# A change to a kernel

A Trainium2 kernel in raw Bass for eight cores. Each change is traced through the code before it is run; then its result is given, and at the end why.

## The inputs

From the reference program:

~~~python
kernel_name = 'mk_flamingo_gated_d1_seqx_r4_4ce9b4'
~~~

The reference program's inputs, by name, type and shape, before any split over the cores:

~~~text
x: float32 [4, 512, 512]
ctx_2048: float32 [4, 512, 512]
g_xattn: float32 [1]
g_ffn: float32 [1]
L0_ffn_w_gate: float32 [2048, 512]
L0_ffn_w_up: float32 [2048, 512]
L0_ffn_w_down: float32 [512, 2048]
~~~

## The kernel

This version passes the check below. Parts that the changes do not touch are left out, as marked.

~~~python
from contextlib import ExitStack
import concourse.bass as bass
from concourse import mybir
F32 = mybir.dt.float32
F32R = mybir.dt.float32r
BF16 = mybir.dt.bfloat16
I32 = mybir.dt.int32
I16 = mybir.dt.int16
ALU = mybir.AluOpType
ACT = mybir.ActivationFunctionType
AX_X = mybir.AxisListType.X
CORES = 8
P = 128
ROUND = 12582912.0
E4M3_STEP = 2.0 ** 20
E4M3_LEAST = 1.5 * 2.0 ** 14
# ... lines 17 to 26 stand in the diff
    KB = D // P
    QUARTERS, _, QW = w_gate.shape
    FF = QUARTERS * QW * P // D
    OB = FF // P
    NM = 3
    TOK = T * P
    GROUPS = OB // 4
    SEQ = T * GROUPS
    AHEAD = 3
    assert (T, D, KB, FF, QUARTERS) == (2, 512, 4, 2048, 4)
    EPS_LN = 1e-5
    C1 = float(D) ** -0.5
    C2 = float(FF) ** -0.5
    es = ExitStack()
    with es:
        def sb(name, shape, dt=F32):
            return es.enter_context(nc.sbuf_tensor(name, shape, dt))
        def sem(name):
            return es.enter_context(nc.semaphore(name))
# ... lines 46 to 48 left out
        x_sb = sb("x_sb", [P, T, D])
        x_c = sb("x_c", [P, T, D])
        stage = sb("stage", [P, T * FF])
        ctx_sb = sb("ctx_sb", [P, KB * D])
        a_sb = sb("a_sb", [P, 2, 512])
        ctx_w = sb("ctx_w", [P, KB * D], BF16)
# ... lines 55 to 58 left out
        had = sb("had", [P, P])
        ident = sb("ident", [P, P])
# ... lines 61 to 65 left out
        def col(k):
            n_cols[0] += k
            return cols[:, n_cols[0] - k:n_cols[0]]
        def blocks(ap):
            return ap.rearrange("p (k n) -> p k n", n=P)
        def tiles(ap, n):
            return ap.rearrange("p (t n) -> p t n", t=n)
        XW = T * D
        xv, xw = stage[:, 0:XW], stage[:, XW:2 * XW].bitcast(BF16)[:, 0:XW]
        xT = tiles(stage[:, 3 * XW:4 * XW], T)
        xdiag = blocks(ternary[:, 2, 0:2 * T * KB * P].bitcast(F32))
        silu_sb = tiles(stage[:, :], SEQ)
        codes = a_sb
        part = tiles(raw[:, 0, 0:T * FF], T)
        z = tiles(raw[:, 0, T * FF:2 * T * FF], T)
        zqT = tiles(raw[:, 1, 0:T * FF // 2].bitcast(BF16), T)
# ... lines 82 to 88 stand in the diff
        xam, xsafe, xrec, xscale, xdq = [col(T * KB) for _ in range(5)]
        cmax = col(1)
        cdiag, csafe, crec, cscale, cdq = [col(KB * KB) for _ in range(5)]
        wpart, wsum, wscale, winv = col(NM * QUARTERS), col(NM), col(NM), col(NM)
        am1, least1, step1, sq1, s1g = col(T), col(T), col(T), col(T), col(T)
        kg, ku, kd, zs, zs127 = col(1), col(1), col(1), col(T), col(T)
        am2 = col(2 * T)
        tm2, rec2, sq2, s2f = [col(T) for _ in range(4)]
        bank = [es.enter_context(nc.psum_tensor(f"bank{i}", [P, 512], F32)) for i in range(8)]
# ... lines 98 to 117 stand in the diff
        ternary_done = [[sem(f"ternary{m}_{k}_done") for k in range(QUARTERS)] for m in range(NM)]
        (st2_done, mv2_done, var2_done, rstd2_done, floor2_done, xc1tr_done, h2hi_done, h2lo_done, rot_done, am1_done, least1_done, step1_done,
         sq1_done, code0_made, yq_done, yqtr_done, xqT_done, kg_done, s1g_done) = [sem(n) for n in (
             "st2_done mv2_done var2_done rstd2_done floor2_done xc1tr_done h2hi_done h2lo_done rot_done am1_done least1_done step1_done "
             "sq1_done code0_made yq_done yqtr_done xqT_done kg_done s1g_done").split()]
        (gate_done, silu_done, up_done, a_done, atr_done, hi_done, lo_done, y_done, ysb_done, pair_done, cross_done, z_pool, z_dve, mag_done,
         kud_done, zs_done, am2_done, tm2_done, rec2_done, sq2_done, s2_done, zr_dve, zr_act, zr_pool, zcode_done, ztr_done, zqT_act, zqT_dve,
         down_done, final_done) = [sem(n) for n in (
             "gate_done silu_done up_done a_done atr_done hi_done lo_done y_done ysb_done pair_done cross_done z_pool z_dve mag_done "
             "kud_done zs_done am2_done tm2_done rec2_done sq2_done s2_done zr_dve zr_act zr_pool zcode_done ztr_done zqT_act zqT_dve "
             "down_done final_done").split()]
        def quarter(t, m, k):
            return t[:, m, QW * k:QW * (k + 1)]
        def spread(ap):
            return ap.unsqueeze(2).to_broadcast([P, ap.shape[1], P])
# ... lines 133 to 146 stand in the diff
                  + [("z", n) for n in Z_ORDER[GROUPS:]] + [("down", n) for n in range(1, len(DOWN))])
        RING = [s for s in ORDER if s[0] in ("gate", "up", "turn", "z")]
        YRING = [s for s in ORDER if s[0] in ("had", "down")]
        def ring_bank(kind, n):
# ... lines 151 to 160 stand in the diff
            t, g = turn(n)
            engine.wait_ge(z_pool if t < T - 1 else z_dve, 2 + 2 * (g % 2))
        def over_part(n):
# ... lines 164 to 177 left out
        def read_out(kind, n):
            if kind == "gate":
                return silu_done, n + 1
            if kind == "up":
                return a_done, n + 1
            if kind == "turn":
                return lo_done, n + 1
# ... lines 185 to 219 stand in the diff
                    w = quarter(raw, m, k)
                    pool.tensor_scalar(quarter(quotient, m, k), w, winv[:, m:m + 1], 0.0, ALU.mult, ALU.add).then_inc(rounded["gpsimd"][m], 1)
            def rsqrt2(t):
                pool.wait_ge(var2_done, t + 1)
                pool.tensor_tensor(rstd2[:, t:t + 1], var2[:, t:t + 1], minus_half[:, t:t + 1], ALU.pow).then_inc(rstd2_done, 1)
# ... lines 225 to 236 left out
            def round_z(n):
                t, g = turn(n)
                if z_rounder(n)[0] == "pool":
                    own = slice(512 * g, 512 * (g + 1))
                    pool.wait_ge(sq2_done, t + 1)
                    last_bit_made(pool, n)
                    pool.tensor_scalar(over_part(n), z[:, t, own], sq2[:, t:t + 1], ROUND, ALU.mult, ALU.add).then_inc(zr_pool, 1)
            def last_bits(t):
                for g in (0, 2, 1, 3):
# ... lines 246 to 256 stand in the diff
        def _(act):
            act.dma_start(ident[:, :], identity).then_inc(ident_loaded, 16)
            act.dma_start(had[:, :], hadamard).then_inc(had_loaded, 16)
            act.dma_start(g_in[0:1, :], gates).then_inc(g_loaded, 16)
            def w_abs(m, k):
                act.wait_ge(w_loaded[m][k], 16)
                act.activation(quarter(ternary, m, k), quarter(raw, m, k), ACT.Abs,
                               accum_out=wpart[:, QUARTERS * m + k:QUARTERS * m + k + 1]).then_inc(wabs_done, 1)
            def w_round(m, k):
                if ROUNDED_BY[m][k] == "scalar":
                    act.wait_ge(winv_done, m + 1)
                    act.activation(quarter(quotient, m, k), quarter(raw, m, k), ACT.Copy, scale=winv[:, m:m + 1]).then_inc(rounded["scalar"][m], 1)
            def keep_xT(t):
# ... lines 270 to 291 stand in the diff
                        last = act.activation(ctx_sb[:, at:at + P], ctx_sb[:, at:at + P], ACT.Copy,
                                              scale=cdq[:, KB * k + n:KB * k + n + 1])
                    last.then_inc(cdq_act, 1)
            def high_h2(t):
                act.wait_ge(xc1tr_done, t + 1)
                act.activation(hi[:, t, :], bank[1 + t][:, :], ACT.Copy).then_inc(h2hi_done, 1)
# ... lines 298 to 330 left out
            def round_z(n):
                t, g = turn(n)
                if z_rounder(n)[0] == "act":
# ... lines 334 to 336 left out
                    if t < T - 1:
                        act.activation(over_part(n), z[:, t, own], ACT.Copy, scale=sq2[:, t:t + 1], bias=ROUND).then_inc(zr_act, 1)
                    else:
                        act.activation(rounded_z(n), z[:, t, own], ACT.Copy, scale=sq2[:, t:t + 1]).then_inc(zr_act, 1)
            act.wait_ge(powers_made, 1)
            act.activation(silu_warm, minus_half[:, 0:1], ACT.Silu)
            act.wait_ge(ident_loaded, 16)
# ... lines 344 to 390 stand in the diff
                    if n == 4:
                        w_round(2, 2)
                    if n == 5:
                        magnitude(0, 0, 2)
                        w_round(2, 3)
# ... lines 396 to 415 left out
        def _(dve):
            dve.memset(ones[:, :], 1.0).then_inc(ones_made, 1)
            dve.memset(cam[:, KB * KB:], 0.0).then_inc(ones_made, 1)
            def statistics(t, of, st, mv, st_done, mv_done):
                dve.bn_stats(st[:, 6 * t:6 * t + 6], of).then_inc(st_done, 1)
                dve.wait_ge(st_done, t + 1)
                dve.bn_aggr(mv[:, 2 * t:2 * t + 2], st[:, 6 * t:6 * t + 6]).then_inc(mv_done, 1)
            def ctx_maximum(k):
# ... lines 424 to 438 stand in the diff
                dve.wait_ge(xam_done, t + 1)
                dve.wait_ge(rstd1_done, t + 1)
# ... lines 441 to 472 stand in the diff
            def x_reciprocal(t):
# ... lines 474 to 500 stand in the diff
            dve.reciprocal(crec, csafe).then_inc(crec_done, 1)
# ... lines 502 to 531 stand in the diff
            def w_mean(m):
                one = slice(m, m + 1)
                dve.wait_ge(wsum_done, m + 1)
                dve.tensor_scalar(wscale[:, one], wsum[:, one], 1.0 / (FF * D), 1e-5, ALU.mult, ALU.max).then_inc(wscale_done, 1)
# ... lines 536 to 540 left out
            def w_round(m, k):
                dve.wait_ge(winv_done, m + 1)
                dve.tensor_scalar(quarter(quotient, m, k), quarter(raw, m, k), winv[:, m:m + 1], None, ALU.mult).then_inc(rounded["vector"][m], 1)
            def w_clamp(m, k):
                if ROUNDED_BY[m][k] == "vector":
                    w_round(m, k)
                dve.wait_ge(*rounded_by(m, k))
                dve.tensor_scalar(quarter(ternary, m, k), quarter(quotient, m, k), 1.0, -1.0, ALU.min, ALU.max).then_inc(ternary_done[m][k], 1)
            def first_sum(t):
                dve.wait_ge(attn_done, t + 1)
                dve.scalar_tensor_tensor(x_c[:, t, :], bank[3 + t][:, :], tg[:, 0:1], x_c[:, t, :], ALU.mult,
# ... lines 552 to 558 stand in the diff
                dve.wait_ge(mv2_done, t + 1)
                dve.tensor_scalar(var2[:, t:t + 1], mv2[:, 2 * t + 1:2 * t + 2], EPS_LN, None, ALU.add).then_inc(var2_done, 1)
            def least_maximum(t):
                dve.wait_ge(rstd2_done, t + 1)
                dve.tensor_scalar(floor2[:, t:t + 1], var2[:, t:t + 1], rstd2[:, t:t + 1], 1e-5 / C1, ALU.mult, ALU.mult).then_inc(floor2_done, 1)
            def low_h2(t):
                dve.wait_ge(h2hi_done, t + 1)
                dve.tensor_tensor(lo[:, t, :], bank[1 + t][:, :], hi[:, t, :].bitcast(F32), ALU.subtract).then_inc(h2lo_done, 1)
            def row_scale(t):
                one = slice(t, t + 1)
                dve.wait_ge(rot_done, t + 1)
                dve.tensor_reduce(am1[:, one], bank[5 + t][:, 1:D], AX_X, ALU.max, apply_absolute_value=True).then_inc(am1_done, 1)
                dve.wait_ge(am1_done, t + 1)
                dve.wait_ge(floor2_done, t + 1)
                dve.tensor_scalar(least1[:, one], am1[:, one], floor2[:, one], 1.0 / 127.0, ALU.max, ALU.mult).then_inc(least1_done, 1)
                dve.wait_ge(least1_done, t + 1)
                dve.reciprocal(sq1[:, one], least1[:, one]).then_inc(sq1_done, 1)
                dve.tensor_scalar(step1[:, one], least1[:, one], rstd2[:, one], None, ALU.mult).then_inc(step1_done, 1)
# ... lines 577 to 593 left out
            def pair(s):
                t, g = turn(s)
                half = paired if t == 0 else part[:, t, 1024 * (g // 2):1024 * (g // 2 + 1)]
                if s == 3:
                    dve.wait_ge(cross_done, 4)
                even, odd = y_sb[:, s // 2 % 2, :], y_bank("had", s)[:, :]
                dve.wait_ge(ysb_done, s // 2 + 1)
                dve.wait_ge(y_done, s + 1)
                dve.tensor_tensor(half[:, 0:512], even, odd, ALU.add).then_inc(pair_done, 1)
                dve.tensor_tensor(half[:, 512:1024], even, odd, ALU.subtract).then_inc(pair_done, 1)
# ... lines 604 to 633 left out
            def keep_zqT(n):
                if z_keeper(n)[0] == "dve":
                    t, g = turn(n)
                    dve.wait_ge(ztr_done, Z_ORDER.index(n) + 1)
# ... lines 638 to 644 stand in the diff
                if first == 0:
# ... lines 646 to 715 stand in the diff
            second_maximum(1, 0, 2)
            second_scale(1)
            for n in Z_ORDER[GROUPS:]:
                round_z(n)
                z_codes(n)
            for n in Z_ORDER[GROUPS:]:
# ... lines 722 to 728 stand in the diff
            pe.wait_ge(ident_loaded, 16)
            pe.wait_ge(cam_done, KB)
            pe.transpose(tiny_camT, cam[:, :], ident[:, :]).then_inc(camT_done, 1)
            pe.wait_ge(cdiag_done, 1)
            pe.matmul(tiny_cmax, ones[:, :], cdiag, start=True, stop=True).then_inc(cspread_done, 1)
# ... lines 734 to 736 left out
            def keep_warm(n):
                for _ in range(n):
                    pe.matmul(bank[7][:, 0:P], ident[:, :], ident[:, :], start=True, stop=True)
            def four_transposes(dst, src):
                for k in range(KB):
                    last = pe.transpose(dst[:, P * k:P * (k + 1)], src[:, P * k:P * (k + 1)], ident[:, :])
                return last
# ... lines 744 to 750 stand in the diff
            def transpose_x(t):
                pe.wait_ge(xq_done, t + 1)
                pe.wait_ge(xdiag_done, t + 1)
                for k in range(KB):
                    at = D * t + P * k
                    last = pe.matmul(bank[1 + t][:, P * k:P * (k + 1)], xv[:, at:at + P], xdiag[:, KB * t + k, :], start=True, stop=True)
                last.then_inc(xtr_done, 1)
            def attend(t, k):
                pe.wait_ge(*dequantised(k))
                pe.wait_ge(xT_done, t + 1)
                last = pe.matmul(bank[3 + t][:, :], xT[:, t, P * k:P * (k + 1)], ctx_sb[:, D * k:D * (k + 1)],
# ... lines 762 to 772 stand in the diff
                pe.matmul(dst, hi[:, s, P * i:P * (i + 1)], had_w[:, window:window + n, :], start=first, stop=False)
                return pe.matmul(dst, lo[:, s, P * i:P * (i + 1)], had_w[:, window:window + n, :], start=False, stop=last)
            def rotate(t):
# ... lines 776 to 784 left out
            def transpose_x1(t):
                pe.wait_ge(xc1_done, t + 1)
                four_transposes(bank[1 + t], x_c[:, t, :]).then_inc(xc1tr_done, 1)
            def transpose_codes(t):
                pe.wait_ge(code0_made, 1)
# ... lines 790 to 797 stand in the diff
            def ring_free(kind, n):
                at = RING.index((kind, n))
                if at >= 4:
                    pe.wait_ge(*read_out(*RING[at - 4]))
            def y_free(kind, n):
                at = YRING.index((kind, n))
# ... lines 804 to 847 left out
            def down(step):
                t, first, size = DOWN[step]
                y_free("down", step)
                for n in Z_ORDER[GROUPS * t:GROUPS * (t + 1)]:
                    pe.wait_ge(ternary_done[2][n % GROUPS], 1)
                    pe.wait_ge(*read_out("z", n))
                    for o in range(4 * (n % GROUPS), 4 * (n % GROUPS) + 4):
                        at = D * o + first
                        last = pe.matmul(y_bank("down", step)[:, 0:size], zqT[:, t, P * o:P * (o + 1)], ternary[:, 2, at:at + size],
                                         start=(o == 0), stop=(o == OB - 1))
                last.then_inc(down_done, 1)
            for kind, n in ORDER:
                if kind == "gate":
# ... lines 861 to 866 stand in the diff
                if kind == "turn":
                    transpose_a(n)
                if kind == "had":
# ... lines 870 to 876 left out
def kernel(x, ctx_2048, g_xattn, g_ffn, L0_ffn_w_gate, L0_ffn_w_up, L0_ffn_w_down):
# ... lines 878 to 880 left out
    B, S, D = x.shape
    FF = L0_ffn_w_gate.shape[0]
    halves = CORES // B
    T = S // halves // P
# ... lines 885 to 896 left out
        b, half = core // halves, core % halves
        rows = np.asarray(x)[b, half * T * P:(half + 1) * T * P]
        own = {"x": rows.reshape(T, P, D), "ctx_t": np.asarray(ctx_2048)[b].T.reshape(D // P, P, S)}
# ... lines 900 to 908 left out
~~~

## The check

Each version is built for the chip and then run in the instruction-level simulator with its race detector on. The run must end, and the outputs must be finite and agree with the reference within bounds. A version can fail by a data race, a semaphore race, a deadlock, NaN or inf, wrong values, a read of memory that it has not written, or a refusal by the build. The simulator fills memory that was never written with NaN and refuses most reads of bytes that still belong to an earlier tile.

## Change 1, to the kernel above

~~~diff
--- before.py
+++ after.py
@@ -17,10 +17,12 @@
 E4M3_MAX = 448.0
 SIGNS = (1, 1, 1, 1, -1, -1, 1, -1, 1, -1)
 WINDOW = (0, 6, 2, 3)
-ROUNDED_BY = (("vector", "vector", "vector", "vector"),
-              ("scalar", "scalar", "vector", "scalar"),
-              ("gpsimd", "gpsimd", "scalar", "scalar"))
-SUMMED_BY_VECTOR = ((0, 2), (0, 3), (2, 2))
+CTX_SCALED_BY = ("act", "pool", "act", "pool")
+CTX_RESTORED_BY = ("pool", "act", "pool", "dve")
+ROUNDED_BY = (("vector", "gpsimd", "scalar", "gpsimd"),
+              ("vector", "scalar", "gpsimd", "vector"),
+              ("gpsimd", "gpsimd", "gpsimd", "gpsimd"))
+SUMMED_BY_VECTOR = ((1, 1), (1, 3))
 def gated_cross_block(nc, x, ctx_t, gates, w_gate, w_up, w_down, hadamard, identity, out):
     T = x.shape[0]
     D = x.shape[2]
@@ -82,7 +84,7 @@
         y_sb = tiles(raw[:, 1, 2048:2048 + 2 * 512], 2)
         mag = tiles(raw[:, 1, 3072:3072 + T * FF], T)
         paired = raw[:, 1, 3072 + T * FF:4096 + T * FF]
-        st1, mv1, var1, rstd1 = col(6 * T), col(2 * T), col(T), col(T)
+        sum1, mean1, less1, square1, var1, rstd1 = col(T), col(T), col(T), col(T), col(T), col(T)
         st2, mv2, var2, rstd2, floor2 = col(6 * T), col(2 * T), col(T), col(T), col(T)
         minus_half, silu_warm = col(T), col(1)
         g_in, g_tanh, tg = col(2), col(2), col(2)
@@ -98,20 +100,22 @@
         tiny = bank[0]
         tiny_gates, tiny_camT, tiny_cmax = tiny[:, 0:2], tiny[:, 2:2 + P], tiny[:, 130:146]
         tiny_w = tiny[:, 146:146 + NM * QUARTERS]
+        xu = [bank[1 + t][:, :] for t in range(T)]
+        ctx_u = [bank[3 + k][:, :] if CTX_SCALED_BY[k] == "act" else ctx_sb[:, D * k:D * (k + 1)] for k in range(KB)]
         ident_loaded, had_loaded, g_loaded, out_stored = [sem(n) for n in ("ident_loaded", "had_loaded", "g_loaded", "out_stored")]
         x_loaded = [sem(f"x{t}_loaded") for t in range(T)]
         ctx_loaded = [sem(f"ctx{k}_loaded") for k in range(KB)]
         w_loaded = [[sem(f"w{m}_{k}_loaded") for k in range(QUARTERS)] for m in range(NM)]
         ones_made, ident16_made, had_made, powers_made, gates_tanh, gates_spread, gates_made = [
             sem(n) for n in ("ones_made", "ident16_made", "had_made", "powers_made", "gates_tanh", "gates_spread", "gates_made")]
-        (st1_done, mv1_done, var1_done, rstd1_done, xc_done, xam_done, xsafe_done, xrec_done, xscale_done, xv_done,
+        (sum1_done, mean1_done, less1_done, square1_done, var1_done, rstd1_done, xc_done, xam_done, xsafe_done, xrec_done, xscale_done, xv_done,
          xw_done, xup_done, xq_done, xdq_done, xdiag_done, xtr_done, xT_done, attn_done, xc1_done, x1_done) = [sem(n) for n in (
-             "st1_done mv1_done var1_done rstd1_done xc_done xam_done xsafe_done xrec_done xscale_done xv_done "
+             "sum1_done mean1_done less1_done square1_done var1_done rstd1_done xc_done xam_done xsafe_done xrec_done xscale_done xv_done "
              "xw_done xup_done xq_done xdq_done xdiag_done xtr_done xT_done attn_done xc1_done x1_done").split()]
-        (cam_done, camT_done, cmax_done, cdiag_done, cspread_done, csafe_done, crec_done, cscale_done, cv_done,
-         cw_done, cup_done, cq_done, cdq_act, cdq_dve) = [sem(n) for n in (
-             "cam_done camT_done cmax_done cdiag_done cspread_done csafe_done crec_done cscale_done cv_done "
-             "cw_done cup_done cq_done cdq_act cdq_dve").split()]
+        (cam_done, camT_done, cmax_done, cdiag_done, cspread_done, csafe_done, crec_done, cscale_done, cv_act, cv_pool,
+         cw_done, cup_done, cq_done, cdq_act, cdq_dve, cdq_pool) = [sem(n) for n in (
+             "cam_done camT_done cmax_done cdiag_done cspread_done csafe_done crec_done cscale_done cv_act cv_pool "
+             "cw_done cup_done cq_done cdq_act cdq_dve cdq_pool").split()]
         (wabs_done, wabs_dve, wspread_done, wsum_done, wscale_done, winv_done) = [sem(n) for n in (
             "wabs_done wabs_dve wspread_done wsum_done wscale_done winv_done").split()]
         rounded = {e: [sem(f"rounded_{e}_{m}") for m in range(NM)] for e in ("scalar", "gpsimd", "vector")}
@@ -133,14 +137,13 @@
         def rounded_by(m, k):
             engine = ROUNDED_BY[m][k]
             return rounded[engine][m], ROUNDED_BY[m][:k + 1].count(engine)
-        DOWN = ((0, 0, D), (T - 1, 0, D // 2), (T - 1, D // 2, D // 2))
+        DOWN = tuple((t, 0, D) for t in range(T))
         Z_ORDER = [GROUPS * t + g for t in range(T) for g in (0, 2, 1, 3)]
         def turn(s):
             return s // GROUPS, s % GROUPS
-        ORDER = [("gate", 0), ("gate", 1)]
+        ORDER = [("gate", s) for s in range(SEQ)]
         for s in range(SEQ):
             ORDER.append(("up", s))
-            ORDER += [("gate", s + 2)] if s + 2 < SEQ else []
             ORDER += [("turn", s - 1)] if s >= 1 else []
             ORDER += [("had", s - 2)] if s >= 2 else []
         ORDER += ([("turn", SEQ - 1), ("had", SEQ - 2), ("had", SEQ - 1)] + [("z", n) for n in Z_ORDER[:GROUPS]] + [("down", 0)]
@@ -151,10 +154,12 @@
             return bank[1 + RING.index((kind, n)) % 4]
         def y_bank(kind, n):
             return bank[5 + YRING.index((kind, n)) % 3]
-        def ctx_restorer(k):
-            return "dve" if k % 2 else "act"
+        def ctx_scaled_to(k):
+            engine = CTX_SCALED_BY[k]
+            return {"act": cv_act, "pool": cv_pool}[engine], CTX_SCALED_BY[:k + 1].count(engine)
         def dequantised(k):
-            return (cdq_act if ctx_restorer(k) == "act" else cdq_dve), k // 2 + 1
+            engine = CTX_RESTORED_BY[k]
+            return {"act": cdq_act, "dve": cdq_dve, "pool": cdq_pool}[engine], CTX_RESTORED_BY[:k + 1].count(engine)
         def part_made(t, n):
             return (cross_done, 2 * n) if t == 0 else (pair_done, GROUPS * t + n)
         def last_bit_made(engine, n):
@@ -185,35 +190,66 @@
             if kind == "z":
                 return (zqT_act if z_keeper(n)[0] == "act" else zqT_dve), z_keeper(n)[1]
             if kind == "down":
-                return final_done, n + 1
+                return final_done, 2 * (n + 1)
             return (ysb_done, n // 2 + 1) if n % 2 == 0 else (pair_done, n + 1)
         block = es.enter_context(nc.Block())
         @block.sync
         def _(sp):
-            sp.dma_start(x_sb[:, 0, :], x[0]).then_inc(x_loaded[0], 16)
+            for t in range(T):
+                sp.dma_start(x_sb[:, t, :], x[t]).then_inc(x_loaded[t], 16)
             for k in range(KB):
                 sp.dma_start(tiles(ctx_sb[:, :], KB)[:, k, :], ctx_t[k]).then_inc(ctx_loaded[k], 16)
-            sp.dma_start(x_sb[:, 1, :], x[1]).then_inc(x_loaded[1], 16)
             for m, w in enumerate((w_gate, w_up, w_down)):
                 for k in range(QUARTERS):
                     sp.dma_start(quarter(raw, m, k), w[k]).then_inc(w_loaded[m][k], 16)
             for n, (t, first, size) in enumerate(DOWN):
-                own = slice(first, first + size)
-                sp.wait_ge(final_done, n + 1)
-                sp.dma_start(out[:, t, own], x_sb[:, t, own]).then_inc(out_stored, 16)
-            sp.wait_ge(out_stored, 16 * len(DOWN))
+                for half in range(2):
+                    own = slice(first + size // 2 * half, first + size // 2 * (half + 1))
+                    sp.wait_ge(final_done, 2 * n + half + 1)
+                    sp.dma_start(out[:, t, own], x_sb[:, t, own]).then_inc(out_stored, 16)
+            sp.wait_ge(out_stored, 2 * 16 * len(DOWN))
         @block.gpsimd
         def _(pool):
             pool.memset(minus_half, -0.5).then_inc(powers_made, 1)
             pool.memset(codes[:, :, 0:1], ROUND).then_inc(code0_made, 1)
+            def first_rsqrt(t):
+                pool.wait_ge(var1_done, t + 1)
+                pool.tensor_tensor(rstd1[:, t:t + 1], var1[:, t:t + 1], minus_half[:, t:t + 1], ALU.pow).then_inc(rstd1_done, 1)
+            def x_diagonal(t):
+                pool.wait_ge(xdq_done, t + 1)
+                for k in range(KB * t, KB * (t + 1)):
+                    last = pool.tensor_scalar(xdiag[:, k, :], ident[:, :], xdq[:, k:k + 1], 0.0, ALU.mult, ALU.add)
+                last.then_inc(xdiag_done, 1)
+            def ctx_scaled(k):
+                if CTX_SCALED_BY[k] == "pool":
+                    pool.wait_ge(cscale_done, 1)
+                    for n in range(KB):
+                        at = D * k + P * n
+                        last = pool.tensor_scalar(ctx_sb[:, at:at + P], ctx_sb[:, at:at + P], cscale[:, KB * k + n:KB * k + n + 1], 0.0,
+                                                  ALU.mult, ALU.add)
+                    last.then_inc(cv_pool, 1)
+            def ctx_dequantised(k):
+                if CTX_RESTORED_BY[k] == "pool":
+                    pool.wait_ge(cq_done, k + 1)
+                    for n in range(KB):
+                        at = D * k + P * n
+                        last = pool.tensor_scalar(ctx_sb[:, at:at + P], ctx_sb[:, at:at + P], cdq[:, KB * k + n:KB * k + n + 1], 0.0,
+                                                  ALU.mult, ALU.add)
+                    last.then_inc(cdq_pool, 1)
+            pool.wait_ge(powers_made, 1)
+            first_rsqrt(0)
+            first_rsqrt(1)
             pool.wait_ge(had_loaded, 16)
             for i, sign in enumerate(SIGNS):
                 last = pool.tensor_scalar(had_w[:, i, :], had[:, :], float(sign), 0.0, ALU.mult, ALU.add)
             last.then_inc(had_made, 1)
-            pool.wait_ge(powers_made, 1)
-            for t in range(T):
-                pool.wait_ge(var1_done, t + 1)
-                pool.tensor_tensor(rstd1[:, t:t + 1], var1[:, t:t + 1], minus_half[:, t:t + 1], ALU.pow).then_inc(rstd1_done, 1)
+            pool.wait_ge(ident_loaded, 16)
+            x_diagonal(0)
+            x_diagonal(1)
+            for k in range(KB):
+                ctx_scaled(k)
+            for k in range(KB):
+                ctx_dequantised(k)
             def w_round(m, k):
                 if ROUNDED_BY[m][k] == "gpsimd":
                     pool.wait_ge(winv_done, m + 1)
@@ -246,11 +282,16 @@
                     last_bit(t, g, ALU.add if g < 2 else ALU.subtract)
             rsqrt2(0)
             rsqrt2(1)
+            w_round(0, 1)
+            w_round(0, 3)
+            w_round(1, 2)
             cross(1)
             w_round(2, 0)
             w_round(2, 1)
             cross(3)
+            w_round(2, 2)
             last_bits(0)
+            w_round(2, 3)
             for n in Z_ORDER:
                 round_z(n)
         @block.scalar
@@ -270,22 +311,38 @@
                 act.wait_ge(xtr_done, t + 1)
                 act.activation(xT[:, t, :], bank[1 + t][:, :], ACT.Copy).then_inc(xT_done, 1)
             def ctx_scaled(k):
-                act.wait_ge(cscale_done, 1)
-                for n in range(KB):
-                    at = D * k + P * n
-                    last = act.activation(ctx_sb[:, at:at + P], ctx_sb[:, at:at + P], ACT.Copy,
-                                          scale=cscale[:, KB * k + n:KB * k + n + 1])
-                last.then_inc(cv_done, 1)
+                if CTX_SCALED_BY[k] == "act":
+                    act.wait_ge(cscale_done, 1)
+                    for n in range(KB):
+                        at = D * k + P * n
+                        last = act.activation(ctx_u[k][:, P * n:P * (n + 1)], ctx_sb[:, at:at + P], ACT.Copy,
+                                              scale=cscale[:, KB * k + n:KB * k + n + 1])
+                    last.then_inc(cv_act, 1)
             def ctx_step(k):
                 own = slice(D * k, D * (k + 1))
-                act.wait_ge(cv_done, k + 1)
-                act.activation(ctx_w[:, own], ctx_sb[:, own], ACT.Abs, scale=E4M3_STEP).then_inc(cw_done, 1)
+                act.wait_ge(*ctx_scaled_to(k))
+                act.activation(ctx_w[:, own], ctx_u[k], ACT.Abs, scale=E4M3_STEP).then_inc(cw_done, 1)
+            def first_total(t):
+                act.wait_ge(x_loaded[t], 16)
+                act.activation(x_c[:, t, :], x_sb[:, t, :], ACT.Copy, accum_out=sum1[:, t:t + 1]).then_inc(sum1_done, 1)
+            def centred(t):
+                act.wait_ge(less1_done, t + 1)
+                act.activation(x_c[:, t, :], x_sb[:, t, :], ACT.Identity, bias=less1[:, t:t + 1]).then_inc(xc_done, 1)
+            def first_squares(t):
+                act.wait_ge(xc_done, t + 1)
+                act.activation(xv[:, D * t:D * (t + 1)], x_c[:, t, :], ACT.Square, accum_out=square1[:, t:t + 1]).then_inc(square1_done, 1)
+            def x_scaled(t):
+                act.wait_ge(xscale_done, t + 1)
+                for k in range(KB):
+                    last = act.activation(xu[t][:, P * k:P * (k + 1)], x_c[:, t, P * k:P * (k + 1)], ACT.Copy,
+                                          scale=xscale[:, KB * t + k:KB * t + k + 1])
+                last.then_inc(xv_done, 1)
             def x_step(t):
                 own = slice(D * t, D * (t + 1))
                 act.wait_ge(xv_done, t + 1)
-                act.activation(xw[:, own], xv[:, own], ACT.Abs, scale=E4M3_STEP).then_inc(xw_done, 1)
+                act.activation(xw[:, own], xu[t], ACT.Abs, scale=E4M3_STEP).then_inc(xw_done, 1)
             def ctx_dequantised(k):
-                if ctx_restorer(k) == "act":
+                if CTX_RESTORED_BY[k] == "act":
                     act.wait_ge(cq_done, k + 1)
                     for n in range(KB):
                         at = D * k + P * n
@@ -344,47 +401,50 @@
             act.activation(ident16[:, :], ident[:, :], ACT.Copy).then_inc(ident16_made, 1)
             act.wait_ge(g_loaded, 16)
             act.activation(g_tanh[0:1, :], g_in[0:1, :], ACT.Tanh).then_inc(gates_tanh, 1)
+            for t in range(T):
+                first_total(t)
+                centred(t)
+                first_squares(t)
+            x_scaled(0)
+            x_step(0)
+            x_scaled(1)
+            x_step(1)
             ctx_scaled(0)
-            x_step(0)
             ctx_step(0)
-            ctx_scaled(1)
             ctx_step(1)
             keep_xT(0)
             ctx_scaled(2)
             ctx_step(2)
-            ctx_dequantised(0)
-            ctx_scaled(3)
-            x_step(1)
             ctx_step(3)
-            ctx_dequantised(2)
+            keep_xT(1)
+            ctx_dequantised(1)
             act.wait_ge(gates_spread, 1)
             act.activation(tg, tiny_gates, ACT.Copy).then_inc(gates_made, 1)
             w_abs(0, 0)
-            keep_xT(1)
             w_abs(0, 1)
-            w_abs(1, 0)
+            w_abs(0, 2)
             high_h2(0)
-            w_abs(1, 1)
+            w_abs(0, 3)
+            w_round(0, 2)
             high_h2(1)
-            w_abs(1, 2)
             quant(0)
             keep_xqT(0)
-            w_abs(1, 3)
             quant(1)
             keep_xqT(1)
-            w_round(1, 0)
+            w_abs(1, 0)
+            w_abs(1, 2)
             for kind, n in ORDER:
                 if kind == "gate":
                     silu(n)
-                    if n == 0:
+                    if n == 7:
                         w_round(1, 1)
-                    if n == 1:
-                        w_round(1, 3)
                     if n == 2:
                         w_abs(2, 0)
                     if n == 3:
                         w_abs(2, 1)
                     if n == 4:
+                        w_abs(2, 2)
+                    if n == 5:
                         w_abs(2, 3)
                 if kind == "turn":
                     high_part(n)
@@ -424,15 +484,14 @@
                 dve.wait_ge(ctx_loaded[k], 16)
                 dve.tensor_reduce(cam[:, KB * k:KB * (k + 1)], blocks(ctx_sb[:, D * k:D * (k + 1)]), AX_X, ALU.max,
                                   apply_absolute_value=True).then_inc(cam_done, 1)
-            def first_statistics(t):
-                dve.wait_ge(x_loaded[t], 16)
-                statistics(t, x_sb[:, t, :], st1, mv1, st1_done, mv1_done)
+            def first_mean(t):
+                one = slice(t, t + 1)
+                dve.wait_ge(sum1_done, t + 1)
+                dve.tensor_scalar(less1[:, one], sum1[:, one], -1.0 / D, None, ALU.mult).then_inc(less1_done, 1)
+                dve.tensor_scalar(mean1[:, one], sum1[:, one], 1.0 / D, None, ALU.mult).then_inc(mean1_done, 1)
             def first_variance(t):
-                dve.wait_ge(mv1_done, t + 1)
-                dve.tensor_scalar(var1[:, t:t + 1], mv1[:, 2 * t + 1:2 * t + 2], EPS_LN, None, ALU.add).then_inc(var1_done, 1)
-            def centred(t):
-                dve.wait_ge(mv1_done, t + 1)
-                dve.tensor_scalar(x_c[:, t, :], x_sb[:, t, :], mv1[:, 2 * t:2 * t + 1], None, ALU.subtract).then_inc(xc_done, 1)
+                dve.wait_ge(square1_done, t + 1)
+                dve.tensor_scalar(var1[:, t:t + 1], square1[:, t:t + 1], 1.0 / D, EPS_LN, ALU.mult, ALU.add).then_inc(var1_done, 1)
             def x_blocks(ap, t):
                 return ap[:, KB * t:KB * (t + 1)]
             def x_safe(t):
@@ -441,32 +500,29 @@
                 dve.tensor_scalar(x_blocks(xsafe, t), x_blocks(xam, t), rstd1[:, t:t + 1], 1e-4, ALU.mult, ALU.max).then_inc(xsafe_done, 1)
             def x_scale(t):
                 dve.wait_ge(xrec_done, t + 1)
-                dve.tensor_scalar(x_blocks(xscale, t), x_blocks(xrec, t), E4M3_MAX, None, ALU.mult).then_inc(xscale_done, 1)
+                dve.tensor_scalar(x_blocks(xscale, t), x_blocks(xrec, t), E4M3_MAX, rstd1[:, t:t + 1], ALU.mult, ALU.mult).then_inc(xscale_done, 1)
             def x_part(ap, t):
                 return ap[:, D * t:D * (t + 1)]
-            def x_scaled(t):
-                dve.wait_ge(xscale_done, t + 1)
-                dve.scalar_tensor_tensor(blocks(x_part(xv, t)), blocks(x_c[:, t, :]), rstd1[:, t:t + 1], spread(x_blocks(xscale, t)), ALU.mult,
-                                         ALU.mult).then_inc(xv_done, 1)
             def x_up(t):
                 dve.wait_ge(xw_done, t + 1)
-                dve.scalar_tensor_tensor(x_part(xv, t), x_part(xw, t), E4M3_LEAST, x_part(xv, t), ALU.max, ALU.add).then_inc(xup_done, 1)
+                dve.scalar_tensor_tensor(xu[t], x_part(xw, t), E4M3_LEAST, xu[t], ALU.max, ALU.add).then_inc(xup_done, 1)
             def x_codes(t):
                 dve.wait_ge(xup_done, t + 1)
-                dve.scalar_tensor_tensor(x_part(xv, t), x_part(xw, t), E4M3_LEAST, x_part(xv, t), ALU.max, ALU.subtract).then_inc(xq_done, 1)
+                dve.scalar_tensor_tensor(x_part(xv, t), x_part(xw, t), E4M3_LEAST, xu[t], ALU.max, ALU.subtract).then_inc(xq_done, 1)
             def ctx_up(k):
                 own = slice(D * k, D * (k + 1))
                 dve.wait_ge(cw_done, k + 1)
-                dve.scalar_tensor_tensor(ctx_sb[:, own], ctx_w[:, own], E4M3_LEAST, ctx_sb[:, own], ALU.max, ALU.add).then_inc(cup_done, 1)
+                dve.scalar_tensor_tensor(ctx_u[k], ctx_w[:, own], E4M3_LEAST, ctx_u[k], ALU.max, ALU.add).then_inc(cup_done, 1)
             def ctx_codes(k):
                 own = slice(D * k, D * (k + 1))
                 dve.wait_ge(cup_done, k + 1)
-                dve.scalar_tensor_tensor(ctx_sb[:, own], ctx_w[:, own], E4M3_LEAST, ctx_sb[:, own], ALU.max, ALU.subtract).then_inc(cq_done, 1)
+                dve.scalar_tensor_tensor(ctx_sb[:, own], ctx_w[:, own], E4M3_LEAST, ctx_u[k], ALU.max, ALU.subtract).then_inc(cq_done, 1)
             def ctx_dequantised(k):
-                own = slice(D * k, D * (k + 1))
-                dve.wait_ge(cq_done, k + 1)
-                dve.tensor_tensor(blocks(ctx_sb[:, own]), blocks(ctx_sb[:, own]), spread(cdq[:, KB * k:KB * (k + 1)]),
-                                  ALU.mult).then_inc(cdq_dve, 1)
+                if CTX_RESTORED_BY[k] == "dve":
+                    own = slice(D * k, D * (k + 1))
+                    dve.wait_ge(cq_done, k + 1)
+                    dve.tensor_tensor(blocks(ctx_sb[:, own]), blocks(ctx_sb[:, own]), spread(cdq[:, KB * k:KB * (k + 1)]),
+                                      ALU.mult).then_inc(cdq_dve, 1)
             def x_maximum(t):
                 dve.wait_ge(xc_done, t + 1)
                 dve.tensor_reduce(x_blocks(xam, t), blocks(x_c[:, t, :]), AX_X, ALU.max, apply_absolute_value=True).then_inc(xam_done, 1)
@@ -474,27 +530,29 @@
                 dve.wait_ge(xsafe_done, t + 1)
                 dve.reciprocal(x_blocks(xrec, t), x_blocks(xsafe, t)).then_inc(xrec_done, 1)
                 dve.tensor_scalar(x_blocks(xdq, t), x_blocks(xsafe, t), -1.0 / E4M3_MAX, None, ALU.mult).then_inc(xdq_done, 1)
-            def x_diagonal(t):
-                dve.wait_ge(xdq_done, t + 1)
-                for k in range(KB * t, KB * (t + 1)):
-                    last = dve.tensor_scalar(xdiag[:, k, :], ident[:, :], xdq[:, k:k + 1], None, ALU.mult)
-                last.then_inc(xdiag_done, 1)
-            first_statistics(0)
+            first_mean(0)
+            x_maximum(0)
+            first_mean(1)
             ctx_maximum(0)
             first_variance(0)
-            ctx_maximum(1)
-            centred(0)
-            ctx_maximum(2)
-            x_maximum(0)
-            ctx_maximum(3)
             x_safe(0)
             x_reciprocal(0)
+            x_scale(0)
+            ctx_maximum(1)
+            x_maximum(1)
+            first_variance(1)
+            ctx_maximum(2)
+            x_safe(1)
+            x_reciprocal(1)
+            x_scale(1)
+            x_up(0)
+            ctx_maximum(3)
+            x_codes(0)
             dve.wait_ge(camT_done, 1)
             dve.tensor_reduce(cmax, tiny_camT, AX_X, ALU.max).then_inc(cmax_done, 1)
-            x_scale(0)
             dve.wait_ge(cmax_done, 1)
             dve.tensor_scalar(cdiag, ident[:, 0:KB * KB], cmax, None, ALU.mult).then_inc(cdiag_done, 1)
-            x_scaled(0)
+            x_up(1)
             dve.wait_ge(cspread_done, 1)
             dve.tensor_scalar(csafe, tiny_cmax, 1e-6, None, ALU.max).then_inc(csafe_done, 1)
             dve.wait_ge(csafe_done, 1)
@@ -502,30 +560,12 @@
             dve.tensor_scalar(cdq, csafe, -1.0 / E4M3_MAX, None, ALU.mult)
             dve.wait_ge(crec_done, 1)
             dve.tensor_scalar(cscale, crec, E4M3_MAX, None, ALU.mult).then_inc(cscale_done, 1)
-            x_up(0)
-            first_statistics(1)
-            x_codes(0)
-            x_diagonal(0)
-            first_variance(1)
-            centred(1)
-            x_maximum(1)
-            ctx_up(0)
-            x_safe(1)
-            ctx_codes(0)
-            x_reciprocal(1)
-            ctx_up(1)
-            x_scale(1)
-            ctx_codes(1)
-            ctx_dequantised(1)
-            x_scaled(1)
-            ctx_up(2)
-            x_diagonal(1)
-            ctx_codes(2)
-            x_up(1)
-            ctx_up(3)
             x_codes(1)
-            ctx_codes(3)
-            ctx_dequantised(3)
+            for k in range(KB):
+                ctx_up(k)
+                ctx_codes(k)
+            for k in range(KB):
+                ctx_dequantised(k)
             def w_sum(m):
                 dve.wait_ge(wspread_done, m + 1)
                 dve.tensor_reduce(wsum[:, m:m + 1], tiny_w[:, QUARTERS * m:QUARTERS * (m + 1)], AX_X, ALU.add).then_inc(wsum_done, 1)
@@ -552,7 +592,8 @@
                                          ALU.add).then_inc(xc1_done, 1)
             def first_output(t):
                 dve.wait_ge(xc1_done, t + 1)
-                dve.tensor_scalar(x_sb[:, t, :], x_c[:, t, :], mv1[:, 2 * t:2 * t + 1], None, ALU.add).then_inc(x1_done, 1)
+                dve.wait_ge(mean1_done, t + 1)
+                dve.tensor_scalar(x_sb[:, t, :], x_c[:, t, :], mean1[:, t:t + 1], None, ALU.add).then_inc(x1_done, 1)
             def second_statistics(t):
                 dve.wait_ge(xc1_done, t + 1)
                 statistics(t, x_c[:, t, :], st2, mv2, st2_done, mv2_done)
@@ -638,7 +679,7 @@
                     dve.tensor_copy(zqT[:, t, 512 * g:512 * (g + 1)], turned_z(n)).then_inc(zqT_dve, 1)
             def final_sum(n):
                 t, first, size = DOWN[n]
-                one, own = slice(t, t + 1), slice(first, first + size)
+                one = slice(t, t + 1)
                 if n == 0:
                     dve.tensor_scalar(kd, wscale[:, 2:3], tg[:, 1:2], 1.0 / 127.0, ALU.mult, ALU.mult).then_inc(kud_done, 1)
                     dve.wait_ge(kud_done, 2)
@@ -646,70 +687,64 @@
                     dve.tensor_scalar(s2f[:, one], tm2[:, one], kd, None, ALU.mult).then_inc(s2_done, 1)
                     dve.wait_ge(s2_done, t + 1)
                 dve.wait_ge(down_done, n + 1)
-                dve.scalar_tensor_tensor(x_sb[:, t, own], y_bank("down", n)[:, 0:size], s2f[:, one], x_sb[:, t, own], ALU.mult,
-                                         ALU.add).then_inc(final_done, 1)
+                for half in range(2):
+                    here, own = slice(size // 2 * half, size // 2 * (half + 1)), slice(first + size // 2 * half, first + size // 2 * (half + 1))
+                    dve.scalar_tensor_tensor(x_sb[:, t, own], y_bank("down", n)[:, here], s2f[:, one], x_sb[:, t, own], ALU.mult,
+                                             ALU.add).then_inc(final_done, 1)
             def w_abs(m, k):
                 at = QUARTERS * m + k
                 dve.wait_ge(w_loaded[m][k], 16)
                 dve.tensor_reduce(wpart[:, at:at + 1], quarter(raw, m, k), AX_X, ALU.add, apply_absolute_value=True).then_inc(wabs_dve, 1)
-            w_abs(0, 2)
             dve.wait_ge(gates_made, 1)
             first_sum(0)
             second_statistics(0)
-            w_abs(0, 3)
+            low_h2(0)
             first_sum(1)
             second_statistics(1)
-            low_h2(0)
-            low_h2(1)
             least_maximum(0)
-            least_maximum(1)
             row_scale(0)
             w_scale(0)
             dve.tensor_scalar(kg, wscale[:, 0:1], C1, None, ALU.mult).then_inc(kg_done, 1)
             w_clamp(0, 0)
-            row_scale(1)
+            low_h2(1)
             dve.wait_ge(kg_done, 1)
             gate_scale(0)
+            w_clamp(0, 1)
+            least_maximum(1)
+            row_scale(1)
             gate_scale(1)
-            w_clamp(0, 1)
+            w_clamp(0, 2)
+            w_abs(1, 1)
+            w_clamp(0, 3)
+            first_output(0)
+            first_output(1)
+            w_abs(1, 3)
             w_scale(1)
-            w_clamp(0, 2)
+            dve.tensor_scalar(ku, wscale[:, 1:2], C1 * C2, None, ALU.mult).then_inc(kud_done, 1)
             w_clamp(1, 0)
-            w_clamp(0, 3)
             w_clamp(1, 1)
             w_clamp(1, 2)
+            w_clamp(1, 3)
+            dve.wait_ge(kud_done, 1)
+            dve.tensor_scalar(zs, step1, ku, None, ALU.mult).then_inc(zs_done, 1)
+            dve.wait_ge(zs_done, 1)
+            dve.tensor_scalar(zs127, zs, 127.0, None, ALU.mult).then_inc(zs_done, 1)
             for kind, n in ORDER:
                 if kind == "up":
                     times_up(n)
-                    if n == 1:
-                        w_clamp(1, 3)
-                        w_abs(2, 2)
-                        first_output(0)
-                        first_output(1)
-                    if n == 6:
-                        w_clamp(2, 1)
-                    if n == 2:
-                        dve.tensor_scalar(ku, wscale[:, 1:2], C1 * C2, None, ALU.mult).then_inc(kud_done, 1)
-                        dve.wait_ge(kud_done, 1)
-                        dve.tensor_scalar(zs, step1, ku, None, ALU.mult).then_inc(zs_done, 1)
-                        dve.wait_ge(zs_done, 1)
-                        dve.tensor_scalar(zs127, zs, 127.0, None, ALU.mult).then_inc(zs_done, 1)
-                        dve.wait_ge(zs_done, 2)
                 if kind == "turn":
                     low_part(n)
                     if n == 3:
                         w_scale(2)
-                    if n == 5:
-                        w_clamp(2, 0)
                     if n == 6:
                         second_maximum(0, 0, 1)
                     if n == 7:
                         second_maximum(0, 1, 1)
+                        dve.wait_ge(zs_done, 2)
                         second_scale(0)
-                        pair(5)
-                        w_clamp(2, 2)
-                        w_clamp(2, 3)
-                if kind == "had" and n in (1, 3, 7):
+                        for k in range(QUARTERS):
+                            w_clamp(2, k)
+                if kind == "had" and n % 2:
                     pair(n)
             for g in (0, 2, 1, 3):
                 last_bit(T - 1, g)
@@ -722,7 +757,6 @@
                 keep_zqT(n)
             final_sum(0)
             final_sum(1)
-            final_sum(2)
         @block.tensor
         def _(pe):
             pe.wait_ge(ones_made, 2)
@@ -744,7 +778,8 @@
             def w_spread(m):
                 by_vector = sum(i <= m for i, _ in SUMMED_BY_VECTOR)
                 pe.wait_ge(wabs_done, QUARTERS * (m + 1) - by_vector)
-                pe.wait_ge(wabs_dve, by_vector)
+                if by_vector:
+                    pe.wait_ge(wabs_dve, by_vector)
                 pe.wait_ge(*((gates_made, 1), (wsum_done, 1), (wsum_done, 2))[m])
                 pe.matmul(tiny_w[:, QUARTERS * m:QUARTERS * (m + 1)], ones[:, :], wpart[:, QUARTERS * m:QUARTERS * (m + 1)],
                           start=True, stop=True).then_inc(wspread_done, 1)
@@ -762,11 +797,15 @@
                                  start=(k == 0), stop=(k == KB - 1))
                 if k == KB - 1:
                     last.then_inc(attn_done, 1)
+            keep_warm(6)
             transpose_x(0)
+            keep_warm(4)
+            transpose_x(1)
+            keep_warm(2)
             for k in range(KB):
                 attend(0, k)
-                if k == 2:
-                    transpose_x(1)
+                if k < KB - 1:
+                    keep_warm(2)
             for k in range(KB):
                 attend(1, k)
             def split_product(dst, s, i, first, last, window, n):
@@ -790,8 +829,9 @@
                 pe.wait_ge(yq_done, t + 1)
                 four_transposes(bank[5 + t], codes[:, t, :]).then_inc(yqtr_done, 1)
             transpose_x1(0)
+            keep_warm(4)
+            rotate(0)
             transpose_x1(1)
-            rotate(0)
             w_spread(0)
             rotate(1)
             transpose_codes(0)
@@ -861,6 +901,7 @@
                     gate(n)
                     if n == 0:
                         transpose_codes(1)
+                    if n == 7:
                         w_spread(1)
                 if kind == "up":
                     up(n)
~~~

### Trace

Step 1. Hunks in order.
- Tables: `ROUNDED_BY` and `SUMMED_BY_VECTOR` rewritten; `CTX_SCALED_BY`, `CTX_RESTORED_BY` added.
- Columns: 10T of `st1, mv1, var1, rstd1` become 6T.
- `xu` = banks 1, 2; `ctx_u` = banks 3, 5 for k = 0, 2, else `ctx_sb`.
- Semaphores: sum/mean/less/square, `cv_act`, `cv_pool`, `cdq_pool`.
- `DOWN` has 2 entries; `ORDER` starts with gates 0 to 7.
- SP: x first; stores in halves on `final_done`.
- Pool: rsqrt, `x_diagonal`, half of the ctx work, more `w_round`.
- ACT: row total, centring, squares, x scaling; new order.
- DVE: new front, moved clamps, `zs`, `pair(5)`.
- PE: `keep_warm`, earlier `transpose_x(1)`, `w_spread(1)` after gate 7.

Step 2. Can the new front deadlock? ACT `first_total(0)` gives `sum1_done` 1; DVE `first_mean(0)` gives `less1_done` 1; ACT centres and squares. DVE then does `x_maximum(0)` and `first_mean(1)`, which needs only `sum1_done` 2, so ACT finishes t=1. DVE `first_variance(0)` feeds Pool `first_rsqrt(0)`, and `x_safe(0)` waits `rstd1_done` 1. Both `x_scale` calls precede `x_up(0)`, while ACT does `x_scaled(0)`, `x_step(0)`, `x_scaled(1)`, `x_step(1)` before `ctx_scaled(0)`. DVE reaches `cscale_done` after `x_up(1)`, which needs only `xw_done` 2. No cycle.

Step 3. Is the x data ordered? `first_total` dumps into `x_c`, and `centred` overwrites it after `less1_done`, which follows `sum1_done`. `first_squares` dumps into `xv`; `x_codes` also writes `xv`, but DVE waited `square1_done` in `first_variance`. In `x_scale`, `rstd1` is covered by the `rstd1_done` wait in `x_safe`. Algebra: x_c·(rstd·448/safe) replaces (x_c·rstd)·(448/safe), a rounding difference only; square1/D + eps is the same variance.

Step 4. PSUM legality. `x_up` has one PSUM input, `xu[t]`; the other is `x_part(xw, t)` in SBUF. The PSUM page of the Trainium skill allows VectorE one PSUM tensor input and 4-byte writes; `xu` is fp32. Pool must not touch PSUM: it scales k=1, 3, whose `ctx_u` is `ctx_sb`, and restores k=0, 2 on `ctx_sb`, where `ctx_codes` puts the codes. Legal.

Step 5. Bank collisions. Bank 1: ACT writes, `xv_done`, ACT reads, `xw_done`, DVE adds, `xup_done`, DVE subtracts, `xq_done`, then PE `transpose_x(0)`. Bank 3: ACT `ctx_scaled(0)`, DVE codes, `cq_done` 1, Pool restore, `cdq_pool` 1, then `attend(0, 0)`. Bank 5 (k=2) is finished by `cq_done` 3, before the attention that precedes `rotate(0)`. `keep_warm` writes bank 7, which no other printed access uses at that time. Bank 0: `tiny_gates` is read after `cq_done` 2, hence after the `csafe` read, and `w_spread(0)` waits `gates_made`. All guarded.

Step 6. Counts for ctx. `ctx_scaled_to`: k=0→act 1, k=1→pool 1, k=2→act 2, k=3→pool 2. `dequantised`: pool 1, act 1, pool 2, dve 1. ACT `ctx_step(1)` waits `cv_pool` 1; Pool gets there after both `x_diagonal` calls, which need `xdq_done` 2, already made before `cscale_done`. ACT `keep_xT(0)` needs `xq_done` 1 and `xdiag_done` 1, both independent of later ACT work; `keep_xT(1)` needs `xq_done` 2, made before DVE's `ctx_up` loop. Complete.

Step 7. `xdiag` lies in `ternary[:, 2, 0:2048]`, exactly quarter (2,0). Its overwriter `w_abs(2, 0)` runs after `silu(2)`, behind gate matmuls issued after `transpose_x`; `xdiag` is read by then.

Step 8. Middle part. ACT `w_round(0, 2)` stands before `high_h2(1)` and needs `winv_done` 1. Does that need `high_h2(1)`? PE `w_spread(0)` follows `transpose_x1(1)` and stands before `rotate(1)`; it needs `wabs_done` 4, already issued. DVE reaches `w_scale(0)` after `row_scale(0)`, needing only `rotate(0)`, and `low_h2(1)` comes later. No cycle. `w_clamp(0, 1)` and `(0, 3)` need Pool counts 1 and 2, after `rsqrt2(1)`, which is fed by `second_statistics(1)`.

Step 9. Sums. `w_spread(0)`: 4 on `wabs_done`, none by vector. m=1: 8−2 = 6 = four plus (1,0), (1,2), and `wabs_dve` 2. m=2: 12−2 = 10. ACT issues them in that order, so no later sum stands in for an earlier one.

Step 10. Gates first. Gate 4 waits `silu_done` 1; gate 7 waits 4. `silu_sb` has eight slots. ACT needs nothing from DVE after `w_clamp(0, 3)` until `w_round(1, 1)` after silu 7; that needs `w_spread(1)`, issued after gate 7. DVE waits in `w_scale(1)` meanwhile, all m=0 clamps being done. Pool `w_round(1, 2)` also needs only `winv_done` 2. up 0 is ring index 8 and waits silu 4's readout; turn 1, index 12, waits up 0. It moves.

Step 11. Reuse of `raw`. Quarter (1,1) holds `y_sb`: `w_round(1, 1)` precedes every turn on ACT. Quarter (1,3) holds `paired`: DVE rounds it before its loop. Quarter (1,2) under `mag`: DVE's `w_clamp(1, 2)` waited for Pool, and every `times_up` leading to z follows. Nothing overwrites unread weights. The definition of `quotient` is left out, so its storage is not judged.

Step 12. Tail. Pool does `cross(1)`, w_round(2,0), (2,1), `cross(3)`, (2,2), `last_bits(0)`, (2,3). `winv_done` 3 comes from `w_scale(2)` at turn 3; the line placing `w_spread(2)` is left out, and the up/turn/had order is unchanged. `pair(3)` waits `cross_done` 4, needing only `cross(1)`. By turn 7 pairs 1, 3, 5 are done, so `w_clamp(2, 3)` is satisfiable: `last_bits(0)` is about t=0 only. `pair(5)` at had 5 precedes turn 7; its `ysb_done` 3 comes from had 4. The wait `zs_done` 2 now stands before `second_scale(0)`; its body is left out.

Step 13. Down. down 0 has YRING index 8, bank 7, waiting had 5; down 1 has bank 5, waiting had 6. N=512 fits one bank. `final_done` reaches 4; SP waits 2n+half+1, and `out_stored` 64 equals four DMAs.

Step 14. No fault was found. The riskiest new access is DVE's in-place work in banks 1, 2, 3, 5 beside ACT and PE; `pe.wait_ge(xq_done, t + 1)` and the `dequantised` waits close it. Left-out helper bodies remain a small risk. The forecast is a pass.

Verdict before the run: it passes the check (chance of passing: 83 in 100).

### Result

The version passed the check.

## Why change 1 passed

A near version deadlocked:

~~~text
DeadlockException: Deadlock detected!
simulate(): machine quiescent with 30 timeline(s) still parked — deadlock:
  core 0 I-139: parked on SemWait { wait: SyncWait { sync_type: semaphore, id: 170, ant_name: Some("winv_done"), wait_mode: sem_ge_imm, wait_value: Some(2), wait_reg: None }, receive_overhead_ns: 35 }
  core 0 I-246: parked on SemWait { wait: SyncWait { sync_type: semaphore, id: 170, ant_name: Some("winv_done"), wait_mode: sem_ge_imm, wait_value: Some(2), wait_reg: None }, receive_overhead_ns: 8 }
[cut]
~~~

From that version to this one (the hunks that bear on the fault; 12 others are left out):

~~~diff
--- before.py
+++ after.py
@@ -411,14 +433,10 @@
             keep_xqT(1)
             w_abs(1, 0)
-            w_abs(1, 1)
             w_abs(1, 2)
-            w_round(1, 0)
             for kind, n in ORDER:
                 if kind == "gate":
                     silu(n)
-                    if n == 0:
+                    if n == 7:
                         w_round(1, 1)
-                    if n == 1:
-                        w_round(1, 3)
                     if n == 2:
                         w_abs(2, 0)
~~~

The narrow place is ACT's `w_round(1, 1)`. It waits for `winv_done` 2, which follows from DVE's `w_scale(1)` (its body is left out); the `w_sum(1)` that it rests on waits for `wspread_done` 2 from PE's `w_spread(1)`. The change moves `w_spread(1)` behind gate 7 and lists all eight gates first. By `ring_free`, gate 5 waits for `silu_done` 2 and gate 7 for `silu_done` 4. ACT may therefore not wait for that scale before it has issued enough silus; `if n == 7:` places the wait after the last one.

The near version called `w_round(1, 1)` at `if n == 0:`. The hunks given as bearing on the fault touch neither the rounding table nor the place of `w_spread(1)`, so both are read here as in this version, although the near version's own lines for them are not printed. With that table ACT's calls `w_round(1, 0)` and `w_round(1, 3)` do nothing, and dropping them changes nothing. On this reading ACT stopped after silu 0, so `silu_done` stayed at 1, PE could not issue gate 5, `w_spread(1)` was never issued and `winv_done` never reached 2. Two instructions, I-139 and I-246, are parked on exactly that count. They are likely Pool's `w_round(1, 2)` and ACT's `w_round(1, 1)`; the message names no engine.

The rule comes from the code: each engine runs its stream in order, so a wait must not stand in front of work that its own producer needs. In the kernel before the change `w_spread(1)` followed gate 0, which needed no silu, and that protected the early rounding.

On a chip. No chip run of this version is shown, and a pass in the simulator leaves that open.

The trace in hindsight. The forecast was right. Step 10 decided it: "gate 7 waits 4" and "`w_round(1, 1)` after silu 7". Recounted: gate 7 needs `silu_done` 4, and ACT by then waits for nothing that lies behind its own rounding.

Step 14 ranked the bank work as riskiest, while the near run failed at the place of step 10.

Some claims rest on left-out lines: step 10's "needs nothing from DVE" (`silu` and `gate`), step 12's "needing only `cross(1)`" and `last_bits(0)` (bodies of the cross and last-bit helpers), and step 13's waits in `y_free`. The pass settles in the simulator that these waits end and that the storage of `quotient`, left open in step 11, does no harm.

To carry over. When a change delays the producer of a count behind more work on one engine, list every engine that waits for that count and check that none of them stops before the work the producer itself waits for, such as the readouts that free its PSUM ring.
